# A change to a kernel

A Trainium2 kernel in Tile. Each change is traced through the code before it is run; then its result is given, and at the end why.

## The inputs

From the reference program:

~~~python
kernel_name = 'mk_xattn_ffn_d1_seqx_r2_b9cb98'
~~~

The reference program's inputs, by name, type and shape:

~~~text
x: float32 [16, 512, 512]
ctx_1024: float32 [16, 120, 512]
L0_xattn_Wq: float32 [512, 512]
L0_xattn_Wk: float32 [512, 512]
L0_xattn_Wv: float32 [512, 512]
L0_xattn_Wo: float32 [512, 512]
L0_ffn_w_gate: float32 [1536, 512]
L0_ffn_w_up: float32 [1536, 512]
L0_ffn_w_down: float32 [512, 1536]
~~~

## The kernel

This version passes the check below. Parts that the changes do not touch are left out, as marked.

~~~python
import math
from contextlib import ExitStack
import concourse.bass as bass
import concourse.tile as tile
from concourse import bass_isa, mybir
from concourse.bass import ts
from concourse._compat import with_exitstack
F32 = mybir.dt.float32
F32R = mybir.dt.float32r
I32 = mybir.dt.int32
I16 = mybir.dt.int16
U16 = mybir.dt.uint16
# ... lines 13 to 15 left out
AX = mybir.AxisListType
PSUM = bass.MemoryType.PSUM
DRAM = bass.MemoryType.DRAM
P = 128
# ... lines 20 to 52 left out
):
    nc = tc.nc
    B, S, D = x.shape
    SK = cx.shape[1]
    FF = w_gate.shape[0]
    ND = D // P
    NF = FF // P
    NQ = S // P
    NG = NH // HG
    BC = 4
# ... lines 63 to 65 left out
    const = ctx.enter_context(tc.tile_pool(name="const", bufs=1))
# ... lines 67 to 73 left out
    max_x = const.tile([P, B * NQ], F32, name="max_x")
    xq_d = [dram.tile([P, NQ, ND, P], I16, name=f"xq_{b}") for b in range(B)]
    wg_d, wu_d, wd_d = (dram.tile([P, NF, 3, D], F32, name=f"w{k}_d") for k in "gud")
    x1_d = [dram.tile([NQ, P, D], F32, name=f"x1_{b}") for b in range(B)]
    g_d, u_d, p_d = (dram.tile([B, P, 2, NF, S // 2], F32, name=f"{n}_d") for n in "gup")
# ... lines 79 to 82 left out
    def inverse_std(pool, var, rstd, nm):
        ve, r0, h = (
            pool.tile([P, NQ], F32, tag=f"ln_{k}", name=f"{k}_{nm}")[:, : var.shape[1]]
# ... lines 86 to 93 left out
    class WeightBlock:
        def __init__(self, pool, bank, w, o, keep, nm):
            self.pool, self.bank, self.w, self.o, self.keep = pool, bank, w, o, keep
            self.nm, self.tag, self.I = f"{nm}_{o}", nm, w.shape[1]
        def load(self):
            self.wt = self.pool.tile(
                [P, self.I], F32, tag=f"raw_{self.tag}", name=f"wt_{self.nm}", bufs=1
            )
            nc.sync.dma_start(self.wt, self.w[ts(self.o, P), :])
        def quantize(self):
            pool, I, tag, nm = self.pool, self.I, self.tag, self.nm
            nb = I // WBLOCK
            wb = self.wt.rearrange("p (n k) -> p n k", k=WBLOCK)
            s = pool.tile([P, nb], F32, tag=f"s_{tag}", name=f"ws_{nm}", bufs=1)
            nc.vector.tensor_reduce(s, wb, AX.X, ALU.max, apply_absolute_value=True)
            nc.vector.tensor_scalar(s, s, 1.0 / 7.0, SCALE_MIN, ALU.mult, ALU.max)
            r = pool.tile([P, nb], F32, tag=f"r_{tag}", name=f"wr_{nm}", bufs=1)
            nc.vector.reciprocal(r, s)
            q = pool.tile([P, I], I16, tag=f"q_{tag}", name=f"wq_{nm}", bufs=1)
            qb = q.rearrange("p (n k) -> p n k", k=WBLOCK)
            nc.vector.tensor_tensor(
                qb, wb, r.unsqueeze(2).to_broadcast([P, nb, WBLOCK]), ALU.mult
            )
            nc.vector.tensor_scalar(q, q, 7.0, -8.0, ALU.min, ALU.max)
            nc.vector.tensor_tensor(
                wb, qb, s.unsqueeze(2).to_broadcast([P, nb, WBLOCK]), ALU.mult
            )
        def turn(self, c):
            tp = self.bank(f"tp_{self.nm}_{c}")
            for i in range(4):
                nc.tensor.transpose(tp[:, ts(i, P)], self.wt[:, ts(4 * c + i, P)], ident)
            def rest():
                hf = self.wt[:, ts(c, 512)]
                hi = hf.bitcast(I32)
                lo, mix = (
                    self.pool.tile([P, 512], F32, tag=f"rot_{k}", name=f"w{k}_{self.nm}_{c}", bufs=2)
                    for k in "ta"
                )
                nc.vector.tensor_scalar(hi, tp.bitcast(I32), HI_BITS, None, ALU.bitwise_and)
                nc.vector.tensor_tensor(lo, tp, hf, ALU.subtract)
                nc.scalar.mul(lo, lo, SPLIT)
                nc.gpsimd.tensor_tensor(mix, lo, hf, ALU.subtract)
                for k, t in enumerate((mix, lo, hf)):
                    self.keep(c, k, t)
            return rest
    with ExitStack() as at:
        wpool = at.enter_context(tc.tile_pool(name="at_w", bufs=1))
        p2 = at.enter_context(tc.tile_pool(name="at_2", bufs=2))
        at.enter_context(tc.manual_schedule(engines={ENG.PE, ENG.DVE, ENG.Activation}))
# ... lines 143 to 151 left out
        def transposed(src, rows, dst, nm):
            n = src.shape[1] // P
            tp = bank(f"tp_{nm}").rearrange("p (n r) -> p n r", r=P)
            for i in range(n):
                nc.tensor.transpose(tp[:, i, :rows], src[:, ts(i, P)], ident[:rows, :rows])
            nc.scalar.copy(dst, tp[:, :n, :rows])
# ... lines 158 to 170 left out
        class Keys:
            def __init__(self, c):
                self.c = c
                self.cT = p2.tile([P, ND, SKC], F32, tag="cT", name=f"cT_{c}", bufs=1)
                self.vt = p2.tile([SK, BC, D], F32, tag="vt", name=f"vt_{c}")
                self.kT = p2.tile([P, NG, BC, P], F32, tag="kT", name=f"kT_{c}")
                if c == 0:
                    self.ct = p2.tile([SK, BC, D], F32, tag="vt", name="ct_0")
                    for i in range(BC):
                        nc.sync.dma_start(self.ct[:, i, :], cx[i])
                self.parts = [
                    (f, i) for f in (self.context, self.value, self.key) for i in range(BC)
                ]
            def go_on(self, n):
                for _ in range(n):
                    if self.parts:
                        f, i = self.parts.pop(0)
                        f(i)
            def context(self, i):
                if self.c == 0:
                    ct = self.ct[:, i, :]
                else:
                    ct = p2.tile([SK, D], F32, tag="ct", name=f"ct_{self.c}_{i}")
                    nc.sync.dma_start(ct, cx[self.c * BC + i])
                transposed(ct, SK, self.cT[:, :, ts(i, SK)], f"c_{self.c}_{i}")
            def value(self, i):
                ps = bank(f"vp_{self.c}_{i}")
                for d in range(ND):
                    nc.tensor.matmul(
                        ps[:SK], lhsT=self.cT[:, d, ts(i, SK)], rhs=wv_sb[:, d, :],
# ... lines 201 to 203 left out
            def key(self, g):
                ps = bank(f"kp_{self.c}_{g}")[:, :SKC]
                for d in range(ND):
                    nc.tensor.matmul(
                        ps, lhsT=wk_sb[:, d, ts(g, P)], rhs=self.cT[:, d, :],
                        start=(d == 0), stop=(d == ND - 1),
                    )
                bc = lambda t: t.unsqueeze(1).to_broadcast([P, BC, SK])
                rotate(self.kT[:, g, :, :SK], ps, bc(cos_k), bc(sin_k), f"k_{self.c}_{g}")
                nc.gpsimd.tensor_copy(self.kT[:, g, :, SK:], self.kT[:, g, :, : P - SK])
        class Element:
            def __init__(self, b):
                self.b = b
                self.xt = p2.tile([P, NQ, D], F32, tag="xt", name=f"xt_{b}", bufs=4)
                nc.sync.dma_start(self.xt, x[b].rearrange("(q p) d -> p q d", p=P))
# ... lines 219 to 236 stand in the diff
                for d in range(ND):
                    nc.tensor.matmul(
                        ps, lhsT=wq_sb[:, d, ts(g, P)], rhs=self.xnT[:, d, :],
                        start=(d == 0), stop=(d == ND - 1),
                    )
                def rest():
                    qT = p2.tile([P, S], F32, tag="qT", name=f"qT_{nm}", bufs=5)
                    rotate(qT, ps, cos_q, sin_q, f"q_{nm}")
                    self.qs.append(qT)
                return rest
# ... lines 247 to 250 left out
            def scores(self, g, kT):
                b, qT = self.b, self.qs[g]
                self.st = [
                    ps_st.tile([P, 2, S], F32, tag="st", name=f"st_{b}_{g}_{i}") for i in range(2)
                ]
                for h in range(HG):
                    nc.tensor.matmul(
                        self.st[h // 2][:, h % 2, :], lhsT=kT[ts(h, DK), g, b % BC, :],
                        rhs=qT[ts(h, DK), :], start=True, stop=True, skip_group_check=True,
                    )
                self.mt = mts[(b * NG + g) % 2]
                for i in range(2):
                    nc.vector.tensor_reduce(
                        self.mt[:, 2 * i : 2 * i + 2, :NB],
                        self.st[i].rearrange("p h (c j) -> p h c j", j=DK),
                        AX.X, ALU.max, apply_transpose=True,
                    )
            def maxima(self, g):
                nm = f"{self.b}_{g}"
                tp = bank(f"tm_{nm}")[:, :P]
                nc.tensor.transpose(tp, self.mt.rearrange("p h c -> p (h c)"), ident)
                mx = p2.tile([P, DK], F32, tag="mx", name=f"mx_{nm}")
                nc.vector.tensor_reduce(
                    mx, tp.rearrange("p (a i) -> p i a", i=DK), AX.X, ALU.max
                )
                t = p2.tile([P, NB, DK], F32, tag="nm", name=f"nm_{nm}", bufs=1)
                nc.vector.tensor_tensor(
                    t, mx.unsqueeze(1).to_broadcast([P, NB, DK]),
                    nrow[:, :NB].unsqueeze(2).to_broadcast([P, NB, DK]), ALU.mult,
                )
                self.nm = t.rearrange("p c i -> p (c i)")
            def exponentials(self, g):
                for h in range(HG):
                    nc.tensor.matmul(
                        self.st[h // 2][:, h % 2, :], lhsT=ones[ts(h, DK), :],
                        rhs=self.nm[ts(h, DK), :],
                        start=False, stop=True, skip_group_check=True,
                    )
                self.e[g] = []
                for i in range(2):
                    e = p2.tile([SK, 2, S], F32, tag="e", name=f"e_{self.b}_{g}_{i}", bufs=4)
                    nc.scalar.activation(e, self.st[i][:SK], AF.Exp)
                    self.e[g].append(e)
            def values(self, g, vt):
                b, e = self.b, self.e.pop(g)
                pv = bank(f"pv_{b}_{g}")
                for h in range(HG):
                    nc.tensor.matmul(
                        pv[ts(h, DK), :], lhsT=vt[:, b % BC, ts(g * HG + h, DK)],
                        rhs=e[h // 2][:, h % 2, :], start=True, stop=True,
                    )
                for h in range(HG):
                    nc.tensor.matmul(
                        self.sm[ts(h, DK), :], lhsT=sel[:SK, g, :], rhs=e[h // 2][:, h % 2, :],
# ... lines 305 to 311 left out
            def divide(self, g, part=slice(0, S)):
                n = part.stop - part.start
                ps = bank(f"rp_{self.b}_{g}_{part.start}")[:, :n]
# ... lines 315 to 319 left out
            def output(self, q):
                ps = bank(f"op_{self.b}_{q}")
                for g in range(NG):
                    nc.tensor.matmul(
                        ps, lhsT=self.ao[:, g, ts(q, P)], rhs=wo_sb[:, g, :],
                        start=(g == 0), stop=(g == NG - 1),
                    )
                def rest():
                    b, x1 = self.b, self.xt[:, q, :]
                    nc.vector.tensor_tensor(x1, ps, x1, ALU.add)
                    row_stats(p2, x1, ln_mv[:, b, q, :], f"f_{b}_{q}")
                return rest
            def inverse(self, q=slice(0, NQ)):
                b = self.b
                inverse_std(p2, ln_mv[:, b, q, 1], ln_rstd[:, b, q], f"f_{b}_{q.start}")
# ... lines 335 to 350 stand in the diff
        el = {0: Element(0)}
        wk_sb = load_weight(wk, "wk_sb")
        cos_q = wpool.tile([P, S], F32, name="cos_q")
        sin_q = wpool.tile([P, S], F32, name="sin_q")
# ... lines 355 to 357 left out
        el[1] = Element(1)
# ... lines 359 to 364 left out
        nc.vector.tensor_reduce(sign, swap, AX.X, ALU.add, negate=True)
# ... lines 366 to 369 left out
        nc.vector.tensor_reduce(
            row, ident.rearrange("p (h r) -> p r h", r=DK), AX.X, ALU.add
# ... lines 372 to 380 left out
        for h in range(HG):
            nc.vector.memset(rep[ts(h, DK), :, ts(h, DK)], 1.0)
# ... lines 383 to 394 left out
        def gate_weight(o):
            return WeightBlock(
                p2, bank, w_gate, o, lambda c, k, t: nc.sync.dma_start(wg_d[:, o, k, :], t), "wg"
            )
        first = [ahead.tile([P, 2, D], F32, tag="a", name=f"first_{i}") for i in range(2)]
        def first_tokens(q):
            t = first[q // 2][:, q % 2, :]
            nc.sync.dma_start(t, x1_d[0][q])
            nc.gpsimd.tensor_scalar(
                t, t, ln_mv[:, 0, q, 0:1], ln_rstd[:, 0, q : q + 1], ALU.subtract, ALU.mult
            )
            transposed(t, P, t.rearrange("p (d t) -> p d t", t=P), f"first_{q}")
        for q in range(NQ):
            el[0].stats(q)
# ... lines 409 to 462 stand in the diff
                    for i in range(NG):
                        old.divide(i)
# ... lines 465 to 491 stand in the diff
        last.reciprocals(halves[0])
        for g in range(NG):
            last.divide(g, halves[0])
# ... lines 495 to 500 stand in the diff
        for q in range(NQ):
            rest()
            last.inverse(slice(q, q + 1))
# ... lines 504 to 512 stand in the diff
    ff = ctx.enter_context(tc.tile_pool(name="ff", bufs=1))
    ps_tp = ctx.enter_context(tc.tile_pool(name="psf_tp", bufs=2, space=PSUM))
    max_g = small.tile([P, NCH], F32, name="max_g")
    top_g = small.tile([P, NCH], F32, name="top_g")
# ... lines 517 to 519 left out
    size = dict(apply_absolute_value=True)
    def bank(nm):
        return ps_tp.tile([P, 512], F32, tag="tp", name=nm)
    def over_all(parts, nm):
        n = len(parts)
        m = small.tile([P, n], F32, name=f"part_{nm}")
        for i, t in enumerate(parts):
            nc.vector.tensor_reduce(m[:, i : i + 1], t, AX.X, ALU.max)
        line = bank(f"line_{nm}")
        nc.tensor.transpose(line[:n, :P], m, ident)
        m1 = small.tile([n, 1], F32, name=f"one_{nm}")
        nc.vector.tensor_reduce(m1, line[:n, :P], AX.X, ALU.max)
# ... lines 532 to 545 left out
    class Pieces:
        def __init__(self, pool, tag, shape, bufs, nm):
            self.mix, self.lo, self.hi = (
                pool.tile(shape, F32R, tag=f"{tag}{k}", name=f"{tag}{k}_{nm}", bufs=bufs)
                for k in ("m", "l", "h")
            )
        def all(self):
# ... lines 553 to 564 stand in the diff
        nc.vector.tensor_tensor(
            as_runs(p.lo, q), q, as_runs(p.hi, q).bitcast(F32), ALU.subtract
        )
        nc.vector.scalar_tensor_tensor(
# ... lines 569 to 573 left out
    def sums(ps, j, n, ks, lhs, rhs):
        for k in ks:
# ... lines 576 to 582 left out
    halves = lambda t: t.rearrange("p f (h t) -> p h f t", t=H)
    part = lambda t, b, f: t[b, :, :, 2 * f : 2 * f + 2, :]
    with ExitStack() as gu:
# ... lines 586 to 589 left out
        class Tokens:
            def __init__(self, b, nm):
                self.b, self.nm, self.p = b, f"{nm}_{b}", []
                self.q = xpool.tile([P, NQ, ND, P], I16, tag="xq", name=f"xq_{self.nm}", bufs=2)
            def high(self, engine=nc.vector):
                d = len(self.p)
                self.p.append(Pieces(xpool, "x", [P, S], 8, f"{self.nm}_{d}"))
                split_high(self.p[d], self.q[:, :, d, :], engine)
            def low(self):
                d = len(self.p) - 1
                split_low(self.p[d], self.q[:, :, d, :])
            def split(self):
                self.high()
                self.low()
        class Chunk:
            def __init__(self, w, x, b, f):
                self.w, self.x, self.b, self.f = w, x, b, f
                self.nm = f"{w.nm}_{b}_{f}"
            def begin(self):
                self.ps = ps_mm.tile([P, 2, S], F32, tag="mm", name=f"mm_{self.nm}")
                lhs = lambda j, d: self.w.made[2 * self.f + j][0][:, ts(d, P)]
# ... lines 611 to 616 left out
            def divide(self):
                nc.scalar.mul(self.ps, self.ps, MIXED)
            def rest(self):
# ... lines 620 to 626 stand in the diff
                self.t = xpool.tile([P, 2, 2, H], F32, tag="t", name=f"t_{self.nm}", bufs=4)
                nc.scalar.copy(self.t, halves(self.ps))
                nc.sync.dma_start(part(dst, self.b, self.f), self.t)
            def largest(self, maxes, **how):
                i = self.b * N2 + self.f
                nc.vector.tensor_reduce(maxes[:, i : i + 1], self.t, AX.XYZ, ALU.max, **how)
        wprep = tc.tile_pool(name="ff_wp", bufs=1)
        wp = wprep.__enter__()
# ... lines 635 to 641 stand in the diff
        for i, t in enumerate(first):
            nc.vector.tensor_scalar(
                xs[0].q[:, 2 * i : 2 * i + 2], t.rearrange("p q (d t) -> p q d t", t=P),
                r_x, None, ALU.mult,
            )
        def load(b):
            xs[b] = Tokens(b, "g")
            xs[b].x1 = wp.tile([P, NQ, D], F32, tag="x1t", name=f"x1t_{b}", bufs=1)
            nc.sync.dma_start(xs[b].x1, x1_d[b].rearrange("q p d -> p q d"))
        def normalize(b):
            for q in range(NQ):
                nc.gpsimd.tensor_scalar(
                    xs[b].x1[:, q, :], xs[b].x1[:, q, :],
                    ln_mv[:, b, q, 0:1], ln_rstd[:, b, q : q + 1], ALU.subtract, ALU.mult,
                )
        def quantize(b):
            xi = wp.tile([P, NQ * D], I16, tag="xi", name=f"xi_{b}")
            nc.scalar.activation(
                xi, xs[b].x1.rearrange("p q d -> p (q d)"), AF.Copy, scale=r_x
            )
            nc.sync.dma_start_transpose(xs[b].q.rearrange("p q d t -> p (q d) t"), xi)
            nc.sync.dma_start(xq_d[b], xs[b].q)
        def up_weight(o):
            keep = lambda c, k, t: nc.sync.dma_start(wu_d[:, o, k, :], t)
            w = WeightBlock(wp, bank, w_up, o, keep, "wu")
            rest = []
            return [
                w.load, w.quantize, lambda: rest.append(w.turn(0)), lambda: rest.pop()()
            ]
        def down_weight(o):
            keep = lambda c, k, t: nc.sync.dma_start(
                wd_d[:, 4 * c : 4 * c + 4, k, ts(o, P)], t.rearrange("p (i q) -> p i q", q=P)
            )
            w = WeightBlock(wp, bank, w_down, o, keep, "wd")
            rest = []
            def turn(c):
                if rest:
                    rest.pop()()
                if c < NF // 4:
                    rest.append(w.turn(c))
            return [w.load, w.quantize, *(lambda c=c: turn(c) for c in range(NF // 4 + 1))]
        for d in range(ND):
            xs[0].high(nc.vector if d < 2 else nc.gpsimd)
# ... lines 685 to 691 stand in the diff
        chunks = [Chunk(wg, b, b, f) for b in range(B) for f in range(N2)]
        chunks += [Chunk(wu, b, b, f) for b in order for f in range(N2)]
        xu = {}
        turns = []
        def tokens_of(i):
            b = chunks[i].b
            return xs[b] if i < NCH or b in order[:2] else xu[b]
        def step(i, before=None, middle=None, after=None):
            nxt = chunks[i + 1] if i + 1 < len(chunks) else None
            if nxt:
                nxt.x = tokens_of(i + 1)
                nxt.begin()
# ... lines 704 to 707 left out
            if nxt:
                nxt.divide()
            if middle:
                middle()
            chunks[i].rest()
            if after:
                after()
        chunks[0].x = xs[0]
# ... lines 716 to 718 left out
        for b in range(B):
            for f in range(N2):
                i = b * N2 + f
                def middle():
                    if f == (0 if b else 2) and b + 1 < B:
                        quantize(b + 1)
                def after():
                    if i > 0:
                        chunks[i - 1].largest(max_g, **size)
# ... lines 728 to 734 stand in the diff
                        normalize(b + 2)
                    if f == 0 and 1 <= b <= NF:
                        ups.extend(up_weight(b - 1))
                    if f == 3 and b % 3 == 2 and b < NF:
                        downs.extend(down_weight(b // 3))
                    for jobs in (downs, ups):
# ... lines 741 to 747 stand in the diff
        by_half = rows.rearrange("p (b h f) -> p b h f", b=B, h=2)
        ap = gu.enter_context(tc.tile_pool(name="ff_act", bufs=2))
        class Gate:
            def __init__(self, g, n, nm):
                self.g, self.n, self.nm = g, n, nm
            def sigmoid(self):
                self.q = ap.tile([P, self.n], I16, tag=f"gq{self.n}", name=f"gq_{self.nm}")
# ... lines 755 to 768 left out
        def gate_load(k):
            if k < NCH:
                c = gate_order[k]
                gt = ap.tile([P, 2, 2, H], F32, tag="gt", name=f"gt_{k}", bufs=6)
                nc.sync.dma_start(gt, part(g_d, c.b, c.f))
                gates[k] = Gate(flat(gt), 2 * S, f"{k}")
                gates[k].tile = gt
# ... lines 776 to 779 left out
        def gate_product(k):
            c, g = gate_order[k], gates[k]
            g.po = ap.tile([P, 2, 2, H], F32, tag="po", name=f"po_{k}")
            nc.gpsimd.tensor_tensor(flat(g.po), flat(g.tile), flat(c.t), ALU.mult)
        def gate_rows(k):
            c = gate_order[k]
            nc.vector.tensor_reduce(
                by_half[:, c.b, :, c.f], gates.pop(k).po, AX.XY, ALU.max, **size
            )
        sig, lag = [], 2
        for k in range(NCH):
            if k in (NCH - 5, NCH - 2):
                lag -= 1
                sig.append([k - lag - 1, k - lag])
            else:
                sig.append([k - lag] if k >= lag else [])
        times = [[]] + sig
        sig.append([])
# ... lines 798 to 806 left out
        R = 2 * H
        NR = NF * S // R
        multiplied, reduced = [], []
        for k in range(NCH):
# ... lines 811 to 814 left out
                    gates[j].sigmoid()
            def middle():
                for j in sig[k]:
# ... lines 818 to 824 stand in the diff
                    b = order[n + 2]
# ... lines 826 to 832 stand in the diff
            for j in times[k]:
                gate_times(j)
            while multiplied:
                gate_rows(multiplied.pop(0))
            step(i, before, middle, None)
            for j in times[k]:
                gate_product(j)
                multiplied.append(j)
            if k == 0:
                chunks[NCH - 1].largest(max_g, **size)
                chunks[NCH - 1].largest(top_g)
            else:
                chunks[i - 1].largest(max_u, **size)
# ... lines 846 to 849 left out
            if k == 3:
# ... lines 851 to 854 left out
                top.times()
                scales_of_p()
                low = small.tile([P, 1], F32, name="low")
# ... lines 858 to 871 stand in the diff
        while len(multiplied) > 1:
            gate_rows(multiplied.pop(0))
        chunks[-1].largest(max_u, **size)
        m_u = over_all([max_u], "u")
        gate_rows(multiplied.pop(0))
        best = small.tile([P, 8], F32, name="best")
        nc.vector.max(best, rows)
        at = small.tile([P, 8], mybir.dt.uint32, name="at")
        nc.vector.max_index(at, best, rows)
        here = small.tile([P, 1], F32, name="here")
        nc.vector.tensor_copy(here, at[:, 0:1])
        elem = small.tile([P, 1], I32, name="elem")
        nc.vector.tensor_scalar(
            elem, here, -(NR - 1) / 2.0, 1.0 / NR, ALU.add, ALU.mult
        )
        nc.vector.scalar_tensor_tensor(
            out=here, in0=elem, scalar=float((P - 1) * NR), in1=here, op0=ALU.mult, op1=ALU.add
        )
        row = small.tile([P, 1], mybir.dt.uint32, name="row")
        nc.vector.tensor_tensor(row, here, first_row, ALU.add)
        got = []
        for k, src in (("p", p_d), ("u", u_d)):
            t = small.tile([P, R], F32, name=f"row_{k}")
            nc.gpsimd.indirect_dma_start(
                out=t, out_offset=None,
                in_=src.rearrange("b p h (k f) t -> (b p h k) (f t)", f=2),
                in_offset=bass.IndirectOffsetOnAxis(ap=row[:, 0:1], axis=0),
            )
            got.append(t)
        s_u, r_u = scale_of(m_u, s_xw, "u")
        nc.vector.tensor_tensor(r_u, r_u, s_xw, ALU.mult)
    with ExitStack() as dn:
        dp = dn.enter_context(tc.tile_pool(name="dn", bufs=2))
# ... lines 905 to 910 left out
        def scales_of_o():
            nc.vector.tensor_tensor(s_pu, s_p, s_u, ALU.mult)
            s, r = scale_of(m_o, s_pu, "o")
# ... lines 914 to 920 stand in the diff
            po = ahead.tile([P, n], F32, tag="a", name=f"po_{nm}")
            nc.vector.tensor_tensor(po, pq, uq, ALU.mult)
            nc.vector.tensor_reduce(out, po, AX.X, ALU.max, **size)
        units = [(b, h) for b in range(B) for h in range(2)]
# ... lines 925 to 931 stand in the diff
            return out
        class Unit:
            def __init__(self, b, h):
                self.b, self.h, self.nm = b, h, f"d_{b}_{h}"
                self.q, self.o = {}, {}
            def tiles(self):
                self.p = [Pieces(dp, "o", [P, 2, H], 12, f"{self.nm}_{i}") for i in range(NF // 2)]
                self.ps = [
                    ps_d.tile([P, D], F32, tag="dn", name=f"dn_{self.nm}_{j}") for j in range(2)
                ]
            def fetch(self, g):
                self.q[g] = factors(self.b, self.h, 4 * g)
            def cast(self, g):
                p, u = self.q[g]
                nm = f"{self.nm}_{g}"
                self.q[g] = [
# ... lines 948 to 954 stand in the diff
                    op0=ALU.mult, op1=ALU.mult,
                )
                self.o[g] = oq
            def high(self, g, engine):
                for j in range(2):
                    split_high(
                        self.p[2 * g + j], self.o[g][:, 2 * j : 2 * j + 2, :], engine
                    )
            def low(self, g):
                for j in range(2):
                    split_low(self.p[2 * g + j], self.o[g][:, 2 * j : 2 * j + 2, :])
            def matmuls(self, j, k, f):
                nc.tensor.matmul(
                    self.ps[j], lhsT=self.p[f // 2].all()[k][:, f % 2, ts(j, P)],
                    rhs=wd.made[f][k], start=(k == 0 and f == 0),
                    stop=(k != 1 and f == NF - 1), skip_group_check=True,
                )
            def sums(self, j, ks):
                for k in ks:
                    for f in range(NF):
# ... lines 975 to 977 left out
            def load(self):
                self.x1 = ahead.tile([P, 2, D], F32, tag="a", name=f"x1_{self.nm}")
                nc.sync.dma_start(
                    self.x1,
                    x1_d[self.b][2 * self.h : 2 * self.h + 2].rearrange("q p d -> p q d"),
                )
            def finish(self):
# ... lines 985 to 989 left out
                nc.sync.dma_start(
                    out[self.b, ts(self.h, H), :].rearrange("(q p) d -> p q d", p=P), self.x1,
                )
        us = [Unit(b, h) for b, h in units]
        def first_pieces():
            u = us[0]
# ... lines 996 to 1002 stand in the diff
            if n == 0:
                for f in range(NF):
                    for j in range(2):
                        u.matmuls(j, 0, f)
# ... lines 1007 to 1013 stand in the diff
                nxt.high(0, nc.gpsimd)
            u.divide(0)
            if n > 0:
                u.sums(1, (0,))
            if nxt:
                nxt.cast(1)
                nxt.product(1)
                nxt.high(1, nc.gpsimd)
            u.divide(1)
            u.sums(0, (1, 2))
            if n > 0:
                us[n - 1].finish()
            if nxt:
                nxt.cast(2)
                nxt.low(0)
                nxt.product(2)
                nxt.high(2, nc.gpsimd)
            u.sums(1, (1, 2))
            if nxt:
                nxt.low(1)
                nxt.low(2)
        def first_unit():
            scales_of_o()
            first_pieces()
            unit(0)
# ... lines 1039 to 1044 stand in the diff
                u.tiles()
            pq, uq = (quantized(t, r, R, k, "best") for t, r, k in zip(got, (r_p, r_u), "pu"))
            m2 = small.tile([P, 2], F32, name="m2")
            largest_product(pq, uq, R, m2[:, 0:1], "best")
# ... lines 1049 to 1061 stand in the diff
            for i, unit_f in enumerate(every):
                p, _ = factors(*unit_f)
                nc.vector.tensor_reduce(max_p[:, i : i + 1], p, AX.X, ALU.max, **size)
            nc.vector.tensor_copy(m_p, over_all([max_p], "all_p"))
            scales_of_p()
            max_o = small.tile([P, len(every)], F32, name="max_o")
            for i, unit_f in enumerate(every):
                nm = f"all_{i}"
                q = [
                    quantized(t, r, 4 * H, k, nm)
                    for t, r, k in zip(factors(*unit_f), (r_p, r_u), "pu")
                ]
                largest_product(*q, 4 * H, max_o[:, i : i + 1], nm)
# ... lines 1075 to 1081 stand in the diff
            for n in range(1, len(us)):
                if n + 1 < len(us):
                    us[n + 1].tiles()
                us[n].load()
                unit(n)
            us[-1].finish()
# ... lines 1088 to 1104 left out
def kernel(**inputs):
# ... lines 1106 to 1114 left out
    for name, a in given.items():
        a = _np.ascontiguousarray(a)
        arrays[f"in_{name}_dram"] = a
        args.append(nc.dram_tensor(f"in_{name}_dram", a.shape, _mybir.dt.from_np(a.dtype), kind="ExternalInput").ap())
    for i, (shape, dtype) in enumerate(_OUTS):
        dt = _mybir.dt.from_np(_np.dtype(dtype))
        args.append(nc.dram_tensor(f"out_{i}_dram", shape, dt, kind="ExternalOutput").ap())
# ... lines 1122 to 1126 left out
~~~

## The check

Each version is built for the chip and then run in the instruction-level simulator with its race detector on. The run must end, and the outputs must be finite and agree with the reference within bounds. A version can fail by a data race, a semaphore race, a deadlock, NaN or inf, wrong values, a read of memory that it has not written, or a refusal by the build. The simulator fills memory that was never written with NaN and refuses most reads of bytes that still belong to an earlier tile. Tile gives a tile its slot at its first write; tiles of one tag take their slots in the order in which the code first writes them, while other ready work may be reordered; a deadlock over slots is found when the kernel is built.

## Change 1, to the kernel above

~~~diff
--- before.py
+++ after.py
@@ -219,18 +219,20 @@
                 self.mv = p2.tile([P, NQ, 2], F32, tag="mv", name=f"mv_{b}")
                 self.rstd = p2.tile([P, NQ], F32, tag="rstd", name=f"rstd_{b}")
                 self.xnT = p2.tile([P, ND, S], F32, tag="xnT", name=f"xnT_{b}")
-                self.qs = []
+                self.qs, self.xn = [], {}
             def stats(self, q):
                 row_stats(p2, self.xt[:, q, :], self.mv[:, q, :], f"a_{self.b}_{q}")
                 if q == NQ - 1:
                     inverse_std(p2, self.mv[:, :, 1], self.rstd, f"a_{self.b}")
-            def turn(self, q, engine=nc.gpsimd):
+            def normalize(self, q, engine=nc.gpsimd):
                 xn = p2.tile([P, D], F32, tag="xn", name=f"xn_{self.b}_{q}", bufs=3)
                 engine.tensor_scalar(
                     xn, self.xt[:, q, :], self.mv[:, q, 0:1], self.rstd[:, q : q + 1],
                     ALU.subtract, ALU.mult,
                 )
-                transposed(xn, P, self.xnT[:, :, ts(q, P)], f"x_{self.b}_{q}")
+                self.xn[q] = xn
+            def turn(self, q):
+                transposed(self.xn.pop(q), P, self.xnT[:, :, ts(q, P)], f"x_{self.b}_{q}")
             def query(self, g):
                 nm = f"{self.b}_{g}"
                 ps = bank(f"qp_{nm}")
@@ -335,16 +337,19 @@
             def end(self):
                 b = self.b
                 nc.sync.dma_start(x1_d[b].rearrange("q p d -> p q d"), self.xt)
-            def largest(self, q, engine=nc.gpsimd):
+            def end_normalize(self, q, engine=nc.gpsimd):
                 b = self.b
                 xn = p2.tile([P, D], F32, tag="xn", name=f"xn1_{b}_{q}", bufs=3)
                 engine.tensor_scalar(
                     xn, self.xt[:, q, :], ln_mv[:, b, q, 0:1], ln_rstd[:, b, q : q + 1],
                     ALU.subtract, ALU.mult,
                 )
-                i = b * NQ + q
+                self.xn[q] = xn
+            def largest(self, q):
+                i = self.b * NQ + q
                 nc.vector.tensor_reduce(
-                    max_x[:, i : i + 1], xn, AX.X, ALU.max, apply_absolute_value=True
+                    max_x[:, i : i + 1], self.xn.pop(q), AX.X, ALU.max,
+                    apply_absolute_value=True,
                 )
         keys = {0: Keys(0)}
         wv_sb = load_weight(wv, "wv_sb")
@@ -409,54 +414,66 @@
         keys[0].go_on(2 * BC)
         tables()
         for q in range(NQ):
-            el[0].turn(q, nc.vector)
+            el[0].normalize(q, nc.vector)
+            el[0].turn(q)
         for q in range(NQ):
             el[1].stats(q)
         keys[0].go_on(BC)
         for g in range(NG):
             rest = el[0].query(g)
-            el[1].turn(g, nc.vector)
+            el[1].normalize(g, nc.vector)
+            el[1].turn(g)
             rest()
         for b in range(B):
             here, nxt, old, older = (el.get(b + i) for i in (0, 1, -1, -2))
             if b + 2 < B:
                 el[b + 2] = Element(b + 2)
             new = el.get(b + 2)
+            weight = gate_weight(b - 1) if 1 <= b <= NF else None
             if b % BC == 1 and b // BC + 1 < B // BC:
                 keys[b // BC + 1] = Keys(b // BC + 1)
             kvs = keys.get(b // BC + 1)
             for g in range(NG):
-                if here and g == 0:
+                if g == 0:
                     here.attend()
-                if here:
-                    here.scores(g, keys[b // BC].kT)
+                here.scores(g, keys[b // BC].kT)
                 rest = []
                 if g < 3:
                     if nxt:
                         rest.append(nxt.query((0, 2, 3)[g]))
                 elif old:
                     rest.append(old.output(2))
-                if here:
-                    here.maxima(g)
+                here.maxima(g)
                 for f in rest:
                     f()
-                if g > 0 and here:
+                if g > 0:
                     here.values(g - 1, keys[b // BC].vt)
-                if g == 0 and old:
+                elif old:
                     old.values(NG - 1, keys[(b - 1) // BC].vt)
-                if here:
-                    here.exponentials(g)
-                if g == 0 and 1 <= b <= NF:
-                    w = gate_weight(b - 1)
-                    w.load()
+                here.exponentials(g)
+                if weight and g == 1:
+                    weight.load()
+                if weight and g == 3:
+                    weight.quantize()
+                if older and g in (1, 2):
+                    for q in (2 * g - 2, 2 * g - 1):
+                        older.largest(q)
+                if older and g < 2:
+                    for q in (2 * g, 2 * g + 1):
+                        older.end_normalize(q)
+                if new and g in (1, 2):
+                    for q in (2 * g - 2, 2 * g - 1):
+                        new.stats(q)
+                if new and g == 2:
+                    for q in range(3):
+                        new.normalize(q)
+                if b == B - 1:
+                    first_tokens(g)
                 if g == 0:
                     if old:
                         old.reciprocals()
                     if nxt:
                         nxt.query(1)()
-                if g == (0 if b < B - 1 else 3) and older:
-                    for q in range(NQ):
-                        older.largest(q)
                 if g < 2 and kvs:
                     kvs.go_on(2)
                 if g == 1 and old:
@@ -465,27 +482,24 @@
                 if g == 2 and old:
                     for q in range(2):
                         old.output(q)()
-                if g == 2 and 1 <= b <= NF:
-                    w.quantize()
-                if g in (1, 2) and new:
-                    for i in range(2):
-                        new.stats(2 * (g - 1) + i)
-                if b == B - 1:
-                    first_tokens(g)
                 if g == 3:
+                    if new:
+                        new.turn(0)
+                        new.normalize(3)
                     if old:
                         old.output(3)()
                         old.end()
                         old.inverse()
-                    if 1 <= b <= NF:
-                        rest_w = w.turn(0)
                     if new:
-                        new.turn(0)
-                    if 1 <= b <= NF:
-                        rest_w()
+                        new.turn(1)
+                    if weight:
+                        rest = weight.turn(0)
                     if new:
-                        for q in range(1, NQ):
-                            new.turn(q)
+                        new.turn(2)
+                    if weight:
+                        rest()
+                    if new:
+                        new.turn(3)
         old, last = el[B - 2], el[B - 1]
         halves = [slice(i * S // 2, (i + 1) * S // 2) for i in range(2)]
         last.values(NG - 1, keys[(B - 1) // BC].vt)
@@ -495,6 +509,7 @@
         last.reciprocals(halves[1])
         rest = last.output(0)
         for q in range(NQ):
+            old.end_normalize(q)
             old.largest(q)
         for g in range(NG):
             last.divide(g, halves[1])
@@ -504,9 +519,11 @@
             if q < NQ - 1:
                 rest = last.output(q + 1)
             if q > 0:
-                last.largest(q - 1, nc.vector)
+                last.end_normalize(q - 1, nc.vector)
+                last.largest(q - 1)
         last.end()
-        last.largest(NQ - 1, nc.vector)
+        last.end_normalize(NQ - 1, nc.vector)
+        last.largest(NQ - 1)
     H = S // 2
     N2 = NF // 2
     small = ctx.enter_context(tc.tile_pool(name="small", bufs=1))
@@ -553,12 +570,14 @@
             return (self.mix, self.lo, self.hi)
     class Weights:
         def __init__(self, w_d, nm):
-            self.w_d, self.nm, self.made = w_d, nm, []
-        def load(self, n=1):
-            for f in range(len(self.made), min(len(self.made) + n, NF)):
-                t = ff.tile([P, 3, 512], F32R, tag="w", name=f"{self.nm}_{f}", bufs=13)
-                nc.sync.dma_start(t.bitcast(F32), self.w_d[:, f, :, :])
-                self.made.append([t[:, k, :] for k in range(3)])
+            self.w_d, self.nm, self.made = w_d, nm, {}
+        def load(self, fs, ks=(0, 1, 2)):
+            for f in fs:
+                p = self.made.setdefault(f, {})
+                for k in ks:
+                    t = ff.tile([P, 512], F32R, tag=f"w{k}", name=f"{self.nm}_{f}_{k}", bufs=13)
+                    nc.sync.dma_start(t.bitcast(F32), self.w_d[:, f, k, :])
+                    p[k] = t
     def split_high(p, q, engine=nc.vector):
         engine.tensor_scalar(as_runs(p.hi, q), q, TO_256, TO_256, ALU.add, ALU.subtract)
     def split_low(p, q):
@@ -620,7 +639,7 @@
                 for j in range(2):
                     sums(
                         self.ps, j, ND, (1, 2),
-                        lambda j, d: [p[:, ts(d, P)] for p in self.w.made[2 * self.f + j]],
+                        lambda j, d: {k: p[:, ts(d, P)] for k, p in self.w.made[2 * self.f + j].items()},
                         lambda j, d: self.x.p[d].all(),
                     )
             def out(self, dst):
@@ -635,7 +654,9 @@
         wg = Weights(wg_d, "wg")
         wu = Weights(wu_d, "wu")
         wd = Weights(wd_d, "wd")
-        wg.load(4)
+        wg.load((0, 1), (0,))
+        wg.load((0, 1), (1, 2))
+        wg.load((2, 3))
         s_x, r_x = scale_of(over_all([max_x], "x"), 1.0, "x")
         s_xw = small.tile([P, 1], F32, name="s_xw")
         xs = {0: Tokens(0, "g")}
@@ -685,7 +706,7 @@
             xs[0].low()
         load(1)
         normalize(1)
-        wg.load(NF - 4)
+        wg.load(range(4, NF))
         nc.sync.dma_start(xq_d[0], xs[0].q)
         nc.vector.tensor_scalar(s_xw, s_x, WHOLE, None, ALU.mult)
         order = [B - 1, B - 2, *range(B - 2)]
@@ -728,7 +749,8 @@
                         chunks[i - 1].largest(top_g)
                     for _ in range((f in (3, 4)) * 2 if b == 0 else f in range(1, 5)):
                         if b + 1 < B:
-                            xs[b + 1].split()
+                            xs[b + 1].high(nc.gpsimd if b else nc.vector)
+                            xs[b + 1].low()
                     if f == 2 and b + 2 < B:
                         load(b + 2)
                     if f == 4 and b + 2 < B:
@@ -741,7 +763,7 @@
                         if jobs:
                             jobs.pop(0)()
                     if b == B - 1:
-                        wu.load(1 if f == 0 else 2)
+                        wu.load((0,) if f == 0 else (2 * f - 1, 2 * f))
                 if b == B - 1 and f == 0:
                     wprep.__exit__(None, None, None)
                 step(i, None, middle, after)
@@ -818,7 +840,7 @@
                     gates[j].sigmoid2()
             def after():
                 if k == 0:
-                    wu.load(1)
+                    wu.load((NF - 1,))
                 if splits:
                     xu[order[n + 1]].low()
                 if n + 2 < B and f == ND:
@@ -826,7 +848,7 @@
                     xu[b] = Tokens(b, "u")
                     nc.sync.dma_start(xu[b].q, xq_d[b])
                 if n == B - 1:
-                    wd.load(1 if f == 0 else 2)
+                    wd.load((0,) if f == 0 else (2 * f - 1, 2 * f), (0,))
             splits = 1 <= n < B - 1 and f < ND
             if splits:
                 xu[order[n + 1]].high(nc.gpsimd)
@@ -858,14 +880,15 @@
                 nc.vector.tensor_scalar(low, m_p, P_LEAST * U16_ONE, None, ALU.is_lt)
                 nc.gpsimd.iota(first_i, pattern=[[0, 1]], base=0, channel_multiplier=NF)
                 nc.vector.tensor_copy(first_row, first_i)
-            after()
             if k == 0:
                 gate_load(0)
-            gate_load(k + 1)
+                gate_load(1)
+            gate_load(k + 2)
+            after()
         for j in times[NCH]:
             gate_times(j)
         chunks[-1].out(u_d)
-        wd.load(NF)
+        wd.load((NF - 1,), (0,))
         for j in times[NCH]:
             gate_product(j)
             multiplied.append(j)
@@ -914,7 +937,7 @@
             nc.vector.tensor_tensor(r_o, r, s_pu, ALU.mult)
             nc.vector.tensor_scalar(s_ow, s, WHOLE, None, ALU.mult)
         def quantized(t, r, n, k, nm):
-            q = dp.tile([P, n], I16, tag=f"{k}q", name=f"{k}q_{nm}", bufs=3)
+            q = dp.tile([P, n], I16, tag=f"{k}q{n}", name=f"{k}q_{nm}", bufs=2 if n > R else 1)
             nc.scalar.activation(q, t, AF.Copy, scale=r)
             return q
         def largest_product(pq, uq, n, out, nm):
@@ -925,7 +948,7 @@
         def factors(b, h, f):
             out = []
             for k, src in (("p", p_d), ("u", u_d)):
-                out.append(dp.tile([P, 4 * H], F32, tag=k, name=f"{k}_{b}_{h}_{f}", bufs=2))
+                out.append(dp.tile([P, 4 * H], F32, tag=k, name=f"{k}_{b}_{h}_{f}", bufs=3))
                 nc.sync.dma_start(
                     out[-1], src[b, :, h, f : f + 4, :].rearrange("p f t -> p (f t)")
                 )
@@ -948,7 +971,7 @@
                     quantized(t, r, 4 * H, k, nm) for t, r, k in ((p, r_p, "p"), (u, r_u, "u"))
                 ]
             def product(self, g):
-                oq = dp.tile([P, 4, H], I16, tag="oq", name=f"oq_{self.nm}_{g}", bufs=3)
+                oq = dp.tile([P, 4, H], I16, tag="oq", name=f"oq_{self.nm}_{g}", bufs=2)
                 pq, uq = self.q.pop(g)
                 nc.vector.scalar_tensor_tensor(
                     out=oq.rearrange("p f t -> p (f t)"), in0=pq, scalar=r_o, in1=uq,
@@ -996,7 +1019,11 @@
             for g in range(3):
                 u.product(g)
                 u.high(g, nc.gpsimd if g else nc.vector)
-                u.low(g)
+                if g == 0:
+                    u.cast(2)
+                else:
+                    u.low(g - 1)
+            u.low(2)
         def unit(n):
             u = us[n]
             nxt = us[n + 1] if n + 1 < len(us) else None
@@ -1007,7 +1034,7 @@
             else:
                 u.sums(0, (0,))
             if nxt:
-                for g in range(3):
+                for g in range(n == 1, 3):
                     nxt.fetch(g)
                 nxt.cast(0)
                 nxt.product(0)
@@ -1039,6 +1066,7 @@
         with tc.manual_schedule(engines=engines):
             for g in range(3):
                 us[0].fetch(g)
+            wd.load(range(NF), (1, 2))
             for g in range(2):
                 us[0].cast(g)
             for u in us[:2]:
@@ -1049,13 +1077,13 @@
             nc.vector.tensor_scalar(m2[:, 1:2], best[:, 1:2], r_u, r_p, ALU.mult, ALU.mult)
             nc.vector.tensor_scalar(m2[:, 1:2], m2[:, 1:2], OVER, OVER_ALL, ALU.mult, ALU.add)
             m2a = over_all([m2[:, 0:1], m2[:, 1:2]], "o")
-            us[0].cast(2)
             nc.vector.tensor_copy(m_o, m2a[:, 0:1])
-            first_unit()
             unsure = small.tile([P, 1], F32, name="unsure")
             nc.vector.tensor_tensor(unsure, m2a[:, 1:2], m2a[:, 0:1], ALU.is_ge)
             again = small.tile([P, 1], I32, name="again")
             nc.vector.tensor_tensor(again, unsure, low, ALU.max)
+            first_unit()
+            us[2].fetch(0)
         with tc.If(nc.values_load(again[0:1, 0:1], min_val=0, max_val=1)):
             every = [(b, h, f) for b, h in units for f in range(0, NF, 4)]
             max_p = small.tile([P, len(every)], F32, name="max_p")
@@ -1075,7 +1103,8 @@
             nc.vector.tensor_copy(m_o, over_all([max_o], "all_o"))
             for g in range(3):
                 us[0].fetch(g)
-                us[0].cast(g)
+                if g < 2:
+                    us[0].cast(g)
             first_unit()
         with tc.manual_schedule(engines=engines):
             us[0].load()
~~~

### Trace

1. The hunks in order.
 - `Element.turn` is split into `normalize` and `turn`, with a dict `self.xn`; tag "xn", 3 slots.
 - `largest` is split into `end_normalize` and `largest`, using the same tag and dict.
 - The loop over `b` moves weight, statistics and normalization work, and drops `if here`.
 - The tail calls the split methods.
 - `Weights` now makes tags w0, w1, w2 ([P, 512], 13 slots each) in place of "w" ([P, 3, 512], 13 slots); `made` becomes a dict. Callers change.
 - `high` of the next tokens moves to GpSimd for b > 0.
 - `gate_load` runs two ahead and before `after()`; wd parts 1 and 2 load later.
 - dn tags: `pq{n}`/`uq{n}` 2 or 1 slots, p/u 3, oq 2. `cast(2)`, the `again` computation and `us[2].fetch(0)` move.

2. Is `here` always present without its test? el[0] and el[1] exist, and trip b makes el[b+2] while b+2 < B, so `el.get(b)` is an Element for every b. The `elif old` under `if g > 0` is the old `g == 0 and old` case. Closed.

3. Can three xn slots jam?
 - g=0: `older.end_normalize` 0 and 1 take two slots.
 - g=1: `largest` 0 and 1 come first and free them; then `end_normalize` 2 and 3 write.
 - g=2: `largest` 2 and 3, then `new.normalize` 0, 1, 2 fill all three.
 - g=3: `new.turn(0)` reads xn 0 before `new.normalize(3)` needs its slot; turns 1, 2, 3 follow.
 
 Each slot's last reader precedes the writer that needs it, even on the ordered DVE and PE streams. After the loop, `old.end_normalize(q)` alternates with `old.largest(q)`. Closed.

4. Tag xt has 4 slots, and trip b has elements b-2 to b+2 alive. Does `new.stats(0)` at g=1 stand ahead of something its DMA needs? `Element(b+2)` loads into the slot of b-2, last read by `older.end_normalize(3)`. That line is at g=1 and precedes `new.stats`. Its own xn slot waits for `largest(0)`/`largest(1)`, which are also earlier on DVE. The chain is DVE largest, GpSimd normalize, DMA, DVE stats, with no return edge. `old.end()`, another reader of xt, ran a trip earlier.

5. Are the statistics ready for `new.normalize`? At g=2 `new.stats(2)` and `stats(3)` come first, and `stats(3)` calls `inverse_std`. For `older`, `old.inverse()` ran at g=3 of the previous trip. Dict keys: `older` popped its attention entries in its own turns long before, so no key is mixed.

6. Gate weight: `load` at g=1, `quantize` at g=3, `turn(0)` later in g=3, `rest()` after `new.turn(2)`. The name `rest` replaces a list already run. Only one bank tile is open across `new.turn(2)`, as formerly across `new.turn(0)`. Raw wt has one slot; the next load is a trip later than the stores made by `rest()`. Closed.

7. Weight space: 13 × 6144 bytes before, 3 × 13 × 2048 = 79,872 now: equal. Indexing: `begin` uses `[0]`, `rest` builds a dict with k as key, and down matmuls use `wd.made[f][k]`. The body of `sums` is left out; the printed lists were indexed by piece, with ks (1, 2), and the dict answers the same subscripts.

8. Are all pieces loaded? The pieces per unit run over three groups of four, so NF = 12 and N2 = 6. wu: f=0 gives 0, f=1 to 5 give 1 to 10, and k=0 gives 11. wd part 0 has the same pattern, ending with `wd.load((NF - 1,), (0,))`. wd parts 1 and 2 load with `range(NF)` before any down matmul. All 36 tiles of each part exist.

9. Slot turnover: per part, wg is 0–11, wu 12–23, wd 24–35, over 13 slots.
 - wu 1, 2 (13, 14) replace wg 0, 1, read by the f=0 chunk whose `rest` has run by f=1.
 - wu 9, 10 (21, 22) replace wg 8, 9, chunk f=4, done at f=5.
 - wd 1, 2 (25, 26) replace wu 0, 1; wd 11 (35) replaces wu 10, after the last chunk.
 
 Parts 1 and 2 load still later. Nothing waits forward.

10. Gates: does two-ahead overrun 6 gt slots? Normal lag makes `gate_times`/`gate_product` of k-3 run in trip k, before `gate_load(k + 2)`. Then gates k-2 to k+2 live: five. The shrinking lag only helps, and `if k < NCH` stops the tail. At k=0 loads 0 to 2 read g_d of order[0] = B-1, f 0 to 2, whose chunks finished trips earlier. Closed.

11. `xs[b+1].high(nc.gpsimd)`: GpSimd `tensor_scalar` from SBUF int16 into SBUF pieces, no PSUM, the form `xs[0].high` already gives GpSimd. `low` follows and reads hi.

12. dn slots. Casts 0 and 1 fill pq1024's two slots; "best" has n = R = 512 and its own tag. `cast(2)` follows `product(0)`, which pops cast 0's tiles. oq with two slots: `product(2)` needs oq 0, whose last reader `low(0)` is in the g=1 trip, ahead of it. In `unit`, `nxt.low(0)` precedes `nxt.product(2)`. Closed.

13. `us[2].fetch(0)` stays live across the If. Do the If's fetches have slots? One of three p slots is held, leaving two. In the If, fetch 0/cast 0, fetch 1/cast 1, fetch 2 hold at most two more. In `unit(0)`, us[1] fetches three; the third waits for `nxt.cast(0)`, which needs only the first. Slots come from a free pool, so the held one is passed over. The fetched data are raw p and u, cast later with final r_p, r_u, so a changed scale does not spoil them. `range(n == 1, 3)` skips exactly that fetch at n=1; n=0 and n≥2 start at 0.

14. `again` now precedes `first_unit`; it reads m2a and `low`, both already written, and `first_unit` alters neither. In the If, `cast(2)` comes from `first_pieces`, so us[0].q is complete once.

15. Space in dn, H = 256: p/u grow 2 × 4096 = 8192 bytes; quantized tiles go from 12,288 to 2 × (4096 + 1024) = 10,240; oq from 6144 to 4096. Net +4096. Known sum: pieces 73,728 + p/u 24,576 + quantized 10,240 + oq 4096 + weights 79,872 = 192,512, plus row_p/row_u 4096 = 196,608. Of about 212,992 usable, 16,384 remain for `ahead`, `const` and the small tiles. `ahead`'s slot count is left out: two slots take 8192 and leave room, three take 12,288 and leave 4096. The total cannot be closed, and is the one open risk.

16. Weighing: no order, slot or value fault was found. The riskiest new access is the us[2] tile held over the If, closed by the two slots left and by `range(n == 1, 3)`. A space refusal is possible but not shown. The forecast is a pass.

Verdict before the run: it passes the check (chance of passing: 77 in 100).

### Result

The version deadlocked.

~~~text
DeadlockException: Deadlock detected!
Tile p_0_0_0_15069 (needed by I-15067, BassTileConditionalBlock from kernel.py::1087) is waiting for a slot of tag 'p' of pool 'dn' (bufs=3); only 1 of that tag's slots is held (by p_1_0_0_15048), but this control-flow block can't start until as many are free as its body uses.
If the tiles on a line above must be live at the same time, raise bufs= for their tag or give some of them another tag.
  line 1151, in kernel: with _tile.TileContext(nc) as tc:
~~~

## Trying a fix

The message says that the conditional block, through its tile p_0_0_0, waits for tag 'p' of pool dn (bufs=3). One slot is held by p_1_0_0, and the block cannot start until as many are free as its body uses. The units run (0, 0), (0, 1), (1, 0), so p_1_0_0 comes from the change's `us[2].fetch(0)`, placed before `tc.If`. Its reader, `nxt.cast(0)` in `unit(1)`, stands after the block. The body makes p tiles in every `factors` call and uses all three slots; two free ones do not start it. Tag 'u' has the same slip in the same call. A repair must let no p or u tile live across the block. A fourth slot costs 8192 bytes over both tags and the body could use it too. Fetching just after the block still runs ahead of `unit(1)`.

~~~diff
--- before.py
+++ after.py
@@ -1084,5 +1084,4 @@
             nc.vector.tensor_tensor(again, unsure, low, ALU.max)
             first_unit()
-            us[2].fetch(0)
         with tc.If(nc.values_load(again[0:1, 0:1], min_val=0, max_val=1)):
             every = [(b, h, f) for b, h in units for f in range(0, NF, 4)]
@@ -1108,4 +1107,5 @@
             first_unit()
         with tc.manual_schedule(engines=engines):
+            us[2].fetch(0)
             us[0].load()
             for n in range(1, len(us)):
~~~

Before the block, casts 0 to 2 of us[0] and us[1] have read every p and u tile, so all three slots of each tag come free. After it, `us[2].fetch(0)` takes one, `unit(1)` fetches groups 1 and 2 into the others, and `range(n == 1, 3)` still fits. No byte is added. The pq, uq and oq tiles are also used up before the block. What remains is a second fault that the build had not reached, or the unclosed space total. Chance of passing: 85 in 100.

The patched version passed the check.

The run confirms that holding no `p` or `u` tile across the If ends the deadlock, and the check found no second fault behind it; the patched version was not run on a chip. It cures the fault and mends tag `u` in the same move. What it gives up is the part of the prefetch that could run before or during the block: `us[2].fetch(0)` now comes after it, still ahead of `unit(1)`. The try's sentence "A repair must let no p or u tile live across the block" is stricter than the message, which also allows more slots or another tag: a prefetched tile under a tag that the body does not use would not take a slot from the block.

## Why change 1 failed

The deciding rule, which the message states for this block, is that a control-flow block whose body makes all the tiles of a tag that it uses, as here with `p`, starts only when as many slots of that tag are free as its body uses. It counts the body's need as a whole before the first instruction in it. Before the change, each `p` and `u` tile made ahead of the If was also cast ahead of it, in `first_unit()` at the latest, and us[2] was fetched wholly in `unit(1)`, behind the block.

On a chip. The build stops while the instructions are being ordered, so no program exists and nothing reaches a chip.

The trace in hindsight. Step 13 went wrong. It asked the right question, then closed it with "leaving two" and "Slots come from a free pool, so the held one is passed over". That treats the body as instructions that may rotate through whatever slots are left. It was assumed without checking that the block can start while an outer tile holds a slot that its body needs.

The step also counted only the body's `us[0]` fetches and `unit(0)`. It left out both loops over `every`, which call `factors` on the same tags.

Step 16 repeated the error by calling the held tile closed. Step 15's space risk did not occur: the patched version keeps three slots of 4096 bytes for each of p and u, and it builds.

To carry over. When a prefetch is moved ahead of a conditional block and its reader stays behind it, check whether the block's body uses the same tag: the message demands as many free slots as the body uses before the block starts, so a tile held across it that the body itself does not use needs a tag that the body does not touch, or enough spare slots; otherwise the prefetch belongs after the block.
